# A change to a kernel

A Trainium2 kernel in Tile for eight cores. Each change is traced through the code before it is run; then its result is given, and at the end why.

## The inputs

From the reference program:

~~~python
kernel_name = 'mk_adaln_d1_jaxref_r8_e18a4b'
~~~

The reference program's inputs, by name, type and shape, before any split over the cores:

~~~text
L0_attn_x: bfloat16 [2, 1024, 256]
L0_attn_Wq: bfloat16 [256, 256]
L0_attn_Wk: bfloat16 [256, 256]
L0_attn_Wv: bfloat16 [256, 256]
L0_attn_Wg1: bfloat16 [256, 16]
L0_attn_Wg2: bfloat16 [16, 256]
L0_attn_bg2: bfloat16 [256]
L0_attn_Wgate: bfloat16 [256, 256]
L0_attn_norm_w: bfloat16 [16]
L0_attn_Wo: bfloat16 [256, 256]
L0_ffn_gate_w: bfloat16 [8, 256]
L0_ffn_expert_fc1: bfloat16 [8, 176, 256]
L0_ffn_expert_fc2: bfloat16 [8, 176, 256]
L0_ffn_expert_proj: bfloat16 [8, 256, 176]
L0_ffn_shared_fc1: bfloat16 [704, 256]
L0_ffn_shared_fc2: bfloat16 [704, 256]
L0_ffn_shared_proj: bfloat16 [256, 704]
L0_ffn_shared_gate_w: bfloat16 [1, 256]
L0_c: bfloat16 [2, 256]
L0_wmod: bfloat16 [256, 1536]
~~~

## The kernel

This version passes the check below. Parts that the changes do not touch are left out, as marked.

~~~python
import numpy as np
from concourse import bass, mybir
from concourse.kernels.custom_comms.operand import get_peer_info
from concourse.libnrt import PhysicalAddress, logical_to_physical_core_id
AF = mybir.ActivationFunctionType
ALU = mybir.AluOpType
AX = mybir.AxisListType
BF = mybir.dt.bfloat16
F32 = mybir.dt.float32
GROUPS = [list(range(8))]
EPS = 1e-5
C_ID = 0
C_U = 128
C_X0 = 256
C_X1 = 264
C_SU = 272
C_S1 = 400
C_BK = 528
C_RP = 656
C_CM = 784
C_ME = 848
C_N = 850
# ... lines 23 to 44 left out
def input_shard_spec():
    e = ("core_a", "core_b", "hbm")
    return {
        "L0_attn_x": ("core_a", ("core_b", "hbm"), None),
        "L0_c": ("core_a", None),
        "L0_ffn_expert_fc1": (e, None, None),
        "L0_ffn_expert_fc2": (e, None, None),
        "L0_ffn_expert_proj": (e, None, None),
    }
def _to_root(logical, node):
    def address(k):
        return PhysicalAddress.from_phys(logical_to_physical_core_id(k, node), node_id=node)
    return get_peer_info(address(logical), address(logical - logical % 8))
def kernel(tc, ins, outs):
# ... lines 59 to 63 left out
    V, S, T, G = nc.vector, nc.scalar, nc.tensor, nc.gpsimd
    ET = mybir.EngineType
    with tc.sbuf_pool(name="sb", bufs=1) as sb, tc.psum_pool(name="ps", bufs=6) as pp, \
            tc.psum_pool(name="pso", bufs=1) as po, tc.sbuf_pool(name="wk", bufs=4) as wk, \
            tc.tile_pool(name="dram", bufs=1, space=bass.MemoryType.DRAM) as dp, \
            tc.manual_schedule(engines={ET.PE, ET.Activation, ET.DVE, ET.Pool, ET.SP}):
        def ps(shape, name, dt=F32):
            return pp.tile(shape, dt, name=name, tag="ps")
        def sbt(shape, name, dt=BF):
            return sb.tile(shape, dt, name=name)
        mine = [sbt([128, 768], f"mine{i}") for i in range(2)]
        W = [sbt([128, 8, 768], f"W{i}") for i in range(2)]
        st = sbt([128, 66], "st", F32)
        ST = sbt([128, 8, 66], "ST", F32)
        yt = [sbt([128, 256], "y0"), sbt([128, 128], "y1a"), sbt([128, 128], "y1b")]
        YT = [sbt([128, 8, 256], f"Y{t}") for t in range(2)]
        with tc.collective(replica_groups=GROUPS, shared_outs=[W[0][:], W[1][:], ST[:], YT[0][:], YT[1][:]], sems=6) as cc:
            D = nc.sync
# ... lines 82 to 89 left out
            def wload(key, name, eng=D):
                t = sbt([128, 2, 256], name)
                eng.dma_start(out=t[:], in_=ins[key].rearrange("(k p) n -> p k n", p=128))
                return t
# ... lines 94 to 155 left out
            PD = po.tile([128, 512], F32, name="PD", tag="O0")
            def dummy(n, N=512, to=None):
                to = ps([128, 512], "PE") if to is None else to
                for _ in range(n):
                    T.matmul(to[:, 0:N], dm[:, 0:128], dm[:, 0:N], start=True, stop=True)
# ... lines 161 to 195 left out
            def modcol(b0, name):
                m = ps([128, 4], "pm")
                for j in range(4):
                    for k in range(2):
                        T.matmul(m[:, j:j + 1], wm[:, k, b0 + 128 * j:b0 + 128 * j + 128], sT[:, k:k + 1], start=(k == 0), stop=(k == 1))
                o = sbt([128, 4], name, F32)
                V.tensor_copy(out=o[:, 0:2], in_=m[:, 0:2])
                V.tensor_scalar(out=o[:, 2:4], in0=m[:, 2:4], scalar1=1.0, scalar2=None, op0=ALU.add)
                return o
# ... lines 205 to 224 left out
            xq = po.tile([128, 2, 256], BF, name="xq", tag="O1")
# ... lines 226 to 241 left out
            def ga_mm(i):
                gm = ps([128, 256], f"gm{i}")
                b0 = (512, 1280)[i]
                for k in range(2):
                    T.matmul(gm[:], sTb[:, k, :], wm[:, k, b0:b0 + 256], start=(k == 0), stop=(k == 1))
                return gm
            def ga_abs(i, gm):
                S.activation(ga_a[:, i, :], gm[:], AF.Abs, scale=2.0)
            def ga_mul(i, gm):
                V.tensor_scalar(out=ga_s[:, i, :], in0=gm[:], scalar1=0.0, scalar2=0.5, op0=ALU.is_ge, op1=ALU.subtract)
                V.scalar_tensor_tensor(out=gax[:, i, :], in0=ga_a[:, i, :], scalar=0.5, in1=ga_s[:, i, :], op0=ALU.max, op1=ALU.mult)
            kt = ps([128, 2, 256], "kt")
            for t in range(2):
                for k in range(2):
                    T.matmul(kt[:, t, :], hT[:, k, t * 128:t * 128 + 128], wk_[:, k, :], start=(k == 0), stop=(k == 1))
            vp = ps([128, 2, 256], "vp")
            for t in range(2):
                for k in range(2):
                    T.matmul(vp[:, t, :], hT[:, k, t * 128:t * 128 + 128], wv[:, k, :], start=(k == 0), stop=(k == 1))
            kT = po.tile([128, 2, 256], F32, name="kT", tag="O0")
# ... lines 262 to 264 left out
            gm0 = ga_mm(0)
            tA = ps([128, 768], "tA", BF)
            for i in range(2):
                for k in range(2):
                    T.transpose(tA[:, (2 * i + k) * 128:(2 * i + k) * 128 + 128], fA[:, i, k * 128:k * 128 + 128], idn)
            for k in range(2):
                T.transpose(tA[:, 512 + 128 * k:640 + 128 * k], pAB[:, k, 0:128], idn)
            for t in range(2):
                V.tensor_tensor(out=sp[:, t, :], in0=uu[:, t, :], in1=nz[t][:], op=ALU.max)
            S.copy(out=vt[:], in_=vp[:])
            for e in range(2):
                D.dma_start(out=Vd[64 * e:64 * e + 64], in_=vt[64 - 64 * e:128 - 64 * e])
            pid_s = nc.sync.partition_id()
            ga_abs(0, gm0)
            V.tensor_scalar(out=ga_s[:, 0, :], in0=gm0[:], scalar1=0.0, scalar2=0.5, op0=ALU.is_ge, op1=ALU.subtract)
            V.tensor_copy(out=mine[0][:], in_=tA[:])
            def v2(src, x):
                for e in range(2):
                    P = slice(64 * e, 64 * e + 64)
                    for t in range(2):
                        G.tensor_copy(out=V2[P, 2 * t + (e ^ x)].rearrange("p k (r q) -> p k r q", q=160)[:, :, :, 16 * e:16 * e + 16],
                                      in_=src[P, t].rearrange("p (k r e v) -> p k r e v", k=2, e=2, v=16)[:, :, :, e, :])
            v2(vt, 0)
            G.tensor_scalar(out=ga_a[:, 0, :], in0=ga_a[:, 0, :], scalar1=0.5, scalar2=None, op0=ALU.max)
            H = ps([128, 2, 256], "H")
            T.matmul(H[:, 0, :], ct[:, C_SU:C_SU + 128], sp[:, 0, :], start=True, stop=False)
            T.matmul(H[:, 0, :], ct[:, C_S1:C_S1 + 128], sp[:, 1, :], start=False, stop=True)
            T.matmul(H[:, 1, :], ct[:, C_SU:C_SU + 128], sp[:, 1, :], start=True, stop=True)
            gt = [ps([128, 264], f"gt{k}") for k in range(2)]
            Mp = ps([128, 68], "Mp")
            def gt_mm(k):
                for t in range(2):
                    T.matmul(gt[k][:, t * 128:t * 128 + 128], sp[:, t, k * 128:k * 128 + 128], ct[:, C_U:C_U + 128], start=True, stop=True)
                for t in range(2):
                    cx = C_X0 if t == 0 else C_X1
                    T.matmul(gt[k][:, 256:264], sp[:, t, k * 128:k * 128 + 128], ct[:, cx:cx + 8], start=(t == 0), stop=(t == 1))
            gt_mm(0)
            gt_mm(1)
            for k in range(2):
                for t in range(2):
                    T.matmul(Mp[:, 64 + k:65 + k], sp[:, t, k * 128:k * 128 + 128], ct[:, C_S1:C_S1 + 1], start=(t == 0), stop=(t == 1))
            T.matmul(Mp[:, 66:67], ct[0:16, C_RP:C_RP + 128], nw[:], start=True, stop=True)
            qT = po.tile([128, 2, 256], F32, name="qT", tag="O1")
            for m in range(2):
                for k in range(2):
                    T.matmul(qT[:, m, :], wq[:, k, m * 128:m * 128 + 128], hT[:, k, :], start=(k == 0), stop=(k == 1))
            tB = ps([128, 768], "tB", BF)
            for i in range(2):
                for k in range(2):
                    T.transpose(tB[:, (2 * i + k) * 128:(2 * i + k) * 128 + 128], fB[:, i, k * 128:k * 128 + 128], idn)
            for k in range(2):
                T.transpose(tB[:, 512 + 128 * k:640 + 128 * k], pAB[:, k, 128:256], idn)
            eH = sbt([128, 2, 256], "eH", F32)
            Ke = sbt([128, 2, 256], "Ke")
# ... lines 319 to 328 left out
            for k in range(2):
                S.activation(eN[:, k, :], gt[k][:, 0:256], AF.Exp, scale=-1.0)
            S.activation(st[:, 64:66], Mp[:, 64:66], AF.Exp)
            V.tensor_copy(out=nwf[:], in_=Mp[:, 66:67])
# ... lines 333 to 337 left out
            for k in range(2):
                S.activation(eG[:, k, :], gt[k][:], AF.Exp)
            S.copy(out=mine[1][:], in_=tB[:])
            V.tensor_tensor(out=Kh[:, 0, :], in0=kT[:, 0, :], in1=eN[:, 0, :], op=ALU.mult)
            V.tensor_tensor(out=Kh[:, 1, :], in0=kT[:, 1, :], in1=eN[:, 1, :], op=ALU.mult)
            V.tensor_tensor(out=st[:, 0:64].rearrange("p (k e v) -> p k e v", k=2, e=2), in0=Mp[:, 0:64].rearrange("p (k e v) -> p k e v", k=2, e=2),
                            in1=me[:].unsqueeze(1).unsqueeze(3).to_broadcast([128, 2, 2, 16]), op=ALU.mult)
            for e in range(2):
                V.tensor_scalar(out=Kz[:, :, :, e, :], in0=Kh[:].rearrange("p k (c l) -> p k c l", c=4), scalar1=me[:, e:e + 1], scalar2=None, op0=ALU.mult)
            fc = sbt([128, 6, 2, 2], "fc", F32)
            meb = me[:].unsqueeze(1).unsqueeze(1)
            for n0, c in ((0, 0), (3, 1), (5, 2)):
                G.tensor_tensor(out=fc[:, n0:n0 + 1], in0=eG[:, :, 256 + c:257 + c].rearrange("p k c -> p c k").unsqueeze(3).to_broadcast([128, 1, 2, 2]),
                                in1=meb.to_broadcast([128, 1, 2, 2]), op=ALU.mult)
            incS = cc.remote_dma_broadcast_einops(ST[:], st[:], remote_sem=cc.sems[1], repeat="R p f -> S p R f")
            incA = cc.remote_dma_broadcast_einops(W[0][:], mine[0][:], remote_sem=cc.sems[0], repeat="R p f -> S p R f")
            for n, p, c in ((1, 0, 1), (4, 3, 2), (2, 1, 2)):
                G.tensor_tensor(out=fc[:, n:n + 1], in0=fc[:, p:p + 1], in1=eG[:, :, 256 + c:257 + c].rearrange("p k c -> p c k").unsqueeze(3).to_broadcast([128, 1, 2, 2]), op=ALU.mult)
            v2(Vd, 1)
            kp = []
            for k in range(2):
                kp.append(ps([128, 2, 128], "kp", BF))
                for t in range(2):
                    T.transpose(kp[k][:, t, :], Kh[:, k, t * 128:t * 128 + 128], idn)
            KV1 = ps([128, 512], "KV1")
            m2p = KV1[:, 128:160]
            for j in range(4):
                for k in range(2):
                    T.matmul(m2p[:, j:j + 1], wm[:, k, 768 + 128 * j:896 + 128 * j], sT[:, k:k + 1], start=(k == 0), stop=(k == 1))
            for m in range(2):
                T.matmul(m2p[:, 4 + 9 * m:13 + 9 * m], gw[:, m * 128:m * 128 + 128], idn[0:9, 0:9], start=True, stop=True)
            gwm = sbt([128, 2, 9], "gwm", F32)
            m2 = sbt([128, 4], "m2", F32)
            V.tensor_tensor(out=Qh[:, 0, :], in0=qT[:, 0, :], in1=eG[:, 0, 0:256], op=ALU.mult)
            V.tensor_copy(out=m2[:, 0:2], in_=m2p[:, 0:2])
            V.tensor_scalar(out=m2[:, 2:4], in0=m2p[:, 2:4], scalar1=1.0, scalar2=None, op0=ALU.add)
            gwT = sbt([128, 2, 9], "gwT", F32)
            V.tensor_copy(out=gwT[:].rearrange("p k n -> p (k n)"), in_=m2p[:, 4:22])
            V.tensor_tensor(out=gwm[:], in0=gwT[:], in1=m2[:, 2:4].unsqueeze(2).to_broadcast([128, 2, 9]), op=ALU.mult)
            V.tensor_tensor(out=Qh[:, 1, :], in0=qT[:, 1, :], in1=eG[:, 1, 0:256], op=ALU.mult)
            Kt = sbt([128, 2, 256], "Kt")
            for k in range(2):
                S.copy(out=Kt[:, :, k * 128:k * 128 + 128], in_=kp[k][:])
            gp = ps([128, 2, 256], "gp")
            for m in range(2):
                for k in range(2):
                    T.matmul(gp[:, m, :], wgate[:, k, m * 128:m * 128 + 128], hT[:, k, :], start=(k == 0), stop=(k == 1))
            ge = sbt([128, 2, 256], "ge", F32)
            gb_ = sbt([128, 2, 256], "gb_")
            S.activation(ge[:], gp[:], AF.Relu, bias=c40[:])
            KV = [po.tile([128, 2, 2, 32], F32, name="KV0", tag="O0"), KV1[:, 0:128].rearrange("p (t k f) -> p t k f", t=2, k=2)]
            for cp in range(2):
                for t in range(2 - cp):
                    for k in range(2):
                        P = slice(64 * cp, 64 * cp + 64)
                        for r in range(4):
                            c0 = k * 128 + 32 * r
                            T.matmul(KV[cp][32 * r:32 * r + 32, t, k, :], Kt[P, t, c0:c0 + 32], vt[P, t, c0:c0 + 32], start=True, stop=True)
            dummy(2, N=256, to=KV1[:, 256:512])
            AT = [ps([128, 4, 2, 64], f"AT{r}") for r in range(4)]
            for k in range(2):
                for c in range(4):
                    for r in range(4):
                        T.matmul(AT[r][:, c, k, :], Kz[32 * r:32 * r + 32, k, c].rearrange("p e l -> p (e l)"),
                                 Qh[32 * r:32 * r + 32, k, 64 * c:64 * c + 64], start=True, stop=True)
            for j in (0, 2, 1):
                kv = KV[j % 2][:, j // 2].rearrange("p k (e v) -> p (k e) v", v=16)
                n0, m = (0, 3, 5)[j], 3 - j
                V.tensor_tensor(out=Sr[:, n0:n0 + m].rearrange("p c k (e v) -> p c (k e) v", v=16), in0=kv.unsqueeze(1).to_broadcast([128, m, 4, 16]),
                                in1=fc[:, n0:n0 + m].rearrange("p c k e -> p c (k e)").unsqueeze(3).to_broadcast([128, m, 4, 16]), op=ALU.mult)
            def split(dst, src):
                V.tensor_copy(out=dst[:, 0], in_=src)
                V.tensor_tensor(out=dst[:, 1], in0=src, in1=dst[:, 0], op=ALU.subtract)
            gwc = sbt([128, 2, 9], "gwc", F32)
            wgs = sbt([128, 2, 2, 9], "wgs")
            gws = sbt([128, 2, 2, 9], "gws")
            cm = ct[:, C_CM:C_CM + 64]
            Am = sbt([128, 4, 8, 64], "Am")
            Ae = sbt([128, 2, 8, 64], "Ae")
            cmb = cm.unsqueeze(1).to_broadcast([128, 8, 64])
            for r in (2, 3):
                S.copy(out=Ae[:, r - 2], in_=AT[r][:].rearrange("p c k l -> p (c k) l"))
            for r in (0, 1):
                V.tensor_tensor(out=Am[:, r], in0=AT[r][:].rearrange("p c k l -> p (c k) l"), in1=cmb, op=ALU.mult)
            for r in (2, 3):
                V.tensor_tensor(out=Am[:, r], in0=Ae[:, r - 2], in1=cmb, op=ALU.mult)
            S.activation(ge[:], ge[:], AF.Exp, scale=-1.0, bias=c40[:])
            S.activation(ge[:], ge[:], AF.Ln, bias=1.0)
            S.activation(gb_[:], ge[:], AF.Exp, scale=-1.0)
            gbr = sbt([128, 256], "gbr", F32)
            cc.wait_inc(cc.sems[1], incS, acquire=[ST[:]])
            G.tensor_copy(out=Tq[:, 1:4, :], in_=ST[:, bass.ds(gbase, 3), :])
            tq = sbt([128, 64], "tq", F32)
            for j in (2, 3):
                G.tensor_tensor(out=tq[:].rearrange("p (k f) -> p k f", k=2), in0=Tq[:, j - 1, 0:64].rearrange("p (k f) -> p k f", k=2),
                                in1=Tq[:, j, 64:66].unsqueeze(2).to_broadcast([128, 2, 32]), op=ALU.mult)
                G.tensor_tensor(out=Tq[:, j, 0:64], in0=Tq[:, j, 0:64], in1=tq[:], op=ALU.add)
            S0c = sbt([128, 4, 2, 32], "S0c")
            G.tensor_tensor(out=S0c[:], in0=Tq[:, bass.ds(gquart, 1), 0:64].rearrange("p o (k f) -> p o k f", k=2).to_broadcast([128, 4, 2, 32]),
                            in1=eG[:, :, 260:264].rearrange("p k c -> p c k").unsqueeze(3).to_broadcast([128, 4, 2, 32]), op=ALU.mult)
            wH = sbt([128, 320], "wH")
            wHr = sbt([64, 256], "wHr")
            wHp = sbt([128, 256], "wHp")
            uH = [sbt([128, 128], f"uh{t}") for t in range(2)]
            cb = [sbt([128, 128], f"cb{t}") for t in range(2)]
            G.tensor_tensor(out=gax[:, 0, :], in0=ga_a[:, 0, :], in1=ga_s[:, 0, :], op=ALU.mult)
            incB = cc.remote_dma_broadcast_einops(W[1][:], mine[1][:], remote_sem=cc.sems[2], repeat="R p f -> S p R f")
            wog = sbt([128, 2, 256], "wog")
            G.tensor_tensor(out=wog[:], in0=wo[:], in1=gax[:, 0:1, :].to_broadcast([128, 2, 256]), op=ALU.mult)
            G.memset(wH[:, 256:320], 0.0)
            for t in range(2):
                G.memset(cb[t][:], 0.0)
            G.memset(wHp[64:128], 0.0)
            for t in range(2):
                G.memset(uH[t][64:128], 0.0)
            O = [po.tile([128, 2, 128], F32, name=f"O{t}", tag=f"O{t}") for t in range(2)]
            def av(r):
                for c in range(4):
                    for k in range(2):
                        T.matmul(O[c % 2][:, k, 64 * (c // 2):64 * (c // 2) + 64], V2[:, c, k, 128 * r:128 * r + 128],
                                 Am[:, r, c * 2 + k, :], start=False, stop=False)
            def st_mm(L, c, start=False, stop=False):
                t, cp = c // 2, c % 2
                for k in range(2):
                    for r in range(4):
                        R = slice(32 * r, 32 * r + 32)
                        T.matmul(O[cp][R, k, 64 * t:64 * t + 64], L[R, k, :], Qh[R, k, 64 * c:64 * c + 64], start=(start and k == 0), stop=(stop and k == 1))
            for n, c in ((6, 0), (0, 1), (1, 2), (2, 3), (3, 2), (4, 3), (5, 3)):
                st_mm(Sr[:, n], c, start=(n in (6, 0)))
            av(0)
            gm1 = ga_mm(1)
            av(1)
            av(2)
            av(3)
            for c in range(4):
                st_mm(S0c[:, c], c, stop=(c >= 2))
            gc = KV1[:, 160:176]
            for k in range(2):
                T.matmul(gc[:, 0:9], onf[:], gwm[:, k, :], start=(k == 0), stop=(k == 1))
            gs = sbt([128, 2, 256], "gs")
            V.scalar_tensor_tensor(out=gs[:], in0=gp[:], scalar=nwf[:], in1=gb_[:], op0=ALU.mult, op1=ALU.mult)
            sq = sbt([128, 2, 2, 128], "sq")
            rr = sbt([128, 2, 2, 128], "rr", F32)
            rb = sbt([128, 2, 2, 128], "rb")
            og0 = sbt([128, 2, 2, 128], "og0")
            og = sbt([128, 2, 2, 128], "og")
            x1 = sbt([128, 2, 256], "x1", F32)
            xb = sbt([128, 2, 256], "xb")
            h2 = sbt([128, 2, 256], "h2")
            mv2 = sbt([128, 2, 2], "mv2", F32)
            rs2 = sbt([128, 2], "rs2", F32)
            krow = sbt([128, 9], "krow", F32)
            for t in range(2):
                S.activation(sq[:, t], O[t][:], AF.Square)
            def og0_mul(t):
                V.tensor_tensor(out=og0[:, t].rearrange("p k (u l) -> p k u l", u=2), in0=O[t][:].rearrange("p k (u l) -> p k u l", u=2),
                                in1=gs[:].rearrange("p k (u c l) -> p c k u l", u=2, c=2)[:, t], op=ALU.mult)
            ssl = []
            for t in range(2):
                og0_mul(t)
                ss = ps([128, 2, 128], "ss")
                ssl.append(ss)
                for k in range(2):
                    T.matmul(ss[:, k, :], ct[:, C_BK:C_BK + 128], sq[:, t, k, :], start=True, stop=True)
            for t in range(2):
                S.activation(rr[:, t], ssl[t][:], AF.Ln, bias=eps[:])
                S.activation(rb[:, t], rr[:, t], AF.Exp, scale=-0.5)
            ga_abs(1, gm1)
            S.copy(out=gbr[:], in_=gm1[:])
            G.tensor_scalar(out=ga_s[:, 1, :], in0=gbr[:], scalar1=0.0, scalar2=0.5, op0=ALU.is_ge, op1=ALU.subtract)
            G.tensor_scalar(out=ga_a[:, 1, :], in0=ga_a[:, 1, :], scalar1=0.5, scalar2=None, op0=ALU.max)
            dummy(1)
            wgT = ps([128, 2, 256], "wgT", BF)
            for k in range(2):
                for m in range(2):
                    T.transpose(wgT[:, m, k * 128:k * 128 + 128], wog[:, k, m * 128:m * 128 + 128], idn)
            wogT = sbt([128, 2, 256], "wogT")
            Atl = []
            b2 = sbt([128, 2, 6], "b2", F32)
            lgl = []
            def lg_mm(t):
                lg = KV1[:, 224 + 16 * t:240 + 16 * t]
                lgl.append(lg)
                n = 0
                for k in range(2):
                    for h in range(2):
                        T.matmul(lg[:, 0:9], og[:, t, k, :], wgs[:, h, k, :], start=(n == 0), stop=False)
                        T.matmul(lg[:, 0:9], xTr[:, k, t * 128:t * 128 + 128], gws[:, h, k, :], start=False, stop=(n == 3))
                        n += 1
            def x1_add(t):
                V.tensor_tensor(out=x1[:, t, :], in0=Atl[t][:], in1=xr[:, t, :], op=ALU.add)
            def x1_var(t):
                V.bn_aggr(out=mv2[:, t, :], in_=b2[:, t, :])
                if t == 0:
                    S.activation(rs2[:, 0:1], mv2[:, 0, 1:2], AF.Ln, bias=eps[:])
                    S.activation(rs2[:, 0:1], rs2[:, 0:1], AF.Exp, scale=-0.5)
                    S.preload_act_table_set("silu_and_others")
                else:
                    G.tensor_scalar(out=rs2[:, 1:2], in0=mv2[:, 1, 1:2], scalar1=EPS, scalar2=None, op0=ALU.add)
                    G.tensor_tensor(out=rs2[:, 1:2], in0=rs2[:, 1:2], in1=mhalf[:], op=ALU.pow)
            def post3(t):
                V.tensor_scalar(out=xb[:, t, :], in0=x1[:, t, :], scalar1=mv2[:, t, 0:1], scalar2=rs2[:, t:t + 1], op0=ALU.subtract, op1=ALU.mult)
            def post4a(t):
                hp = []
                if t == 1:
                    hp1b = po.tile([128, 2, 128], BF, name="hp1", tag="O1")
                for k in range(2):
                    hp.append(po.tile([128, 128], BF, name=f"hp{t}{k}", tag=f"O{k}") if t == 0 else hp1b[:, k, :])
                    T.transpose(hp[k] if t else hp[k][:], xb[:, t, k * 128:k * 128 + 128], idn)
                return hp
            def post4b(t, hp, ks=(0, 1)):
                for k in ks:
                    o = h2[:, k, t * 128:t * 128 + 128]
                    if t == 0:
                        V.tensor_scalar(out=o, in0=hp[k][:], scalar1=m2[:, 2 + k:3 + k], scalar2=m2[:, k:k + 1], op0=ALU.mult, op1=ALU.add)
                    else:
                        S.activation(o, hp[k], AF.Identity, scale=m2[:, 2 + k:3 + k], bias=m2[:, k:k + 1])
            def At_mm(t):
                V.tensor_tensor(out=og[:, t], in0=og0[:, t], in1=rb[:, t], op=ALU.mult)
                At = ps([128, 256], "At")
                Atl.append(At)
                for k in range(2):
                    T.matmul(At[:], og[:, t, k, :], wog[:, k, :], start=(k == 0), stop=(k == 1))
            dummy(1)
            V.tensor_tensor(out=gwc[:], in0=gwm[:], in1=gc[:, 0:9].unsqueeze(1).to_broadcast([128, 2, 9]), op=ALU.subtract)
            At_mm(0)
            V.tensor_copy(out=wogT[:], in_=wgT[:])
            V.tensor_copy(out=gws[:, 0], in_=gwc[:])
            x1_add(0)
            kr = KV1[:, 176:192]
            for k in range(2):
                T.matmul(kr[:, 0:9], m2[:, k:k + 1].to_broadcast([128, 128]), gwT[:, k, :], start=(k == 0), stop=(k == 1))
            dummy(1)
            At_mm(1)
            V.bn_stats(out=b2[:, 0, :], in_=x1[:, 0, :])
            V.tensor_tensor(out=gws[:, 1], in0=gwc[:], in1=gws[:, 0], op=ALU.subtract)
            x1_var(0)
            WG = KV1[:, 192:224].rearrange("p (m n) -> p m n", m=2)
            for m in range(2):
                n = 0
                for k in range(2):
                    for h in range(2):
                        T.matmul(WG[:, m, 0:9], wogT[:, k, m * 128:m * 128 + 128], gws[:, h, k, :], start=(n == 0), stop=(n == 3))
                        n += 1
            x1_add(1)
            V.tensor_copy(out=wgs[:, 0], in_=WG[:, :, 0:9])
            V.tensor_tensor(out=wgs[:, 1], in0=WG[:, :, 0:9], in1=wgs[:, 0], op=ALU.subtract)
            tHH = ps([128, 2, 256], "tHH", BF)
            tH = tHH[:, 0, :].rearrange("p (a f) -> p a f", f=64)
            for i in range(2):
                for k in range(2):
                    T.transpose(tH[:, 2 * i + k, :], fH[:, i, k * 128:k * 128 + 128], idn[0:64, 0:64])
            for k in range(2):
                T.transpose(tHH[0:64, 1, 128 * k:128 * k + 128], pH[:, k, :], idn)
            dummy(1)
            post3(0)
            hp0 = post4a(0)
            dummy(1)
            lg_mm(0)
            lg_mm(1)
            V.bn_stats(out=b2[:, 1, :], in_=x1[:, 1, :])
            post4b(0, hp0, (0,))
            x1_var(1)
            post4b(0, hp0, (1,))
            V.tensor_copy(out=krow[:], in_=kr[:, 0:9])
            G.tensor_tensor(out=gax[:, 1, :], in0=ga_a[:, 1, :], in1=ga_s[:, 1, :], op=ALU.mult)
            S.copy(out=wH[:, 0:256], in_=tHH[:, 0, :])
            S.copy(out=wHr[:], in_=tHH[0:64, 1, :])
            cc.wait_inc(cc.sems[0], incA, acquire=[W[0][:]])
            for r0 in (0, 4):
                G.tensor_tensor(out=W[0][:, r0:r0 + 4, 512:768], in0=W[0][:, r0:r0 + 4, 512:768],
                                in1=gax[:, 1:2, :].to_broadcast([128, 4, 256]), op=ALU.mult)
            cc.wait_inc(cc.sems[2], incB, acquire=[W[1][:]])
            for r0 in (0, 4):
                G.tensor_tensor(out=W[1][:, r0:r0 + 4, 512:768], in0=W[1][:, r0:r0 + 4, 512:768],
                                in1=gax[:, 1:2, :].to_broadcast([128, 4, 256]), op=ALU.mult)
            G.tensor_tensor(out=wHp[0:64], in0=wHr[:], in1=gax[0:64, 1, :], op=ALU.mult)
            combT = [sbt([16, 128], f"combT{t}") for t in range(2)]
            def w2(n, name, dt=F32):
                return [sbt([128, n], f"{name}{t}", dt) for t in range(2)]
            l9, m8, dd, th, den, ex, sm, mk = (w2(n, nm) for n, nm in ((9, "l9"), (8, "m8"), (8, "dd"), (9, "th"), (8, "den"), (8, "ex"), (1, "sm"), (8, "mk")))
            def rt_logits(t):
                V.scalar_tensor_tensor(out=l9[t][:], in0=lgl[t][:, 0:9], scalar=rs2[:, t:t + 1], in1=krow[:], op0=ALU.mult, op1=ALU.add)
                V.max(out=m8[t][:], in_=l9[t][:, 0:8])
            def rt_tanh(t):
                S.activation(th[t][:, 8:9], l9[t][:, 8:9], AF.Tanh, scale=0.5)
                V.tensor_tensor(out=dd[t][:], in0=l9[t][:, 0:8], in1=m8[t][:, 0:1].to_broadcast([128, 8]), op=ALU.subtract)
                S.activation(th[t][:, 0:8], dd[t][:], AF.Tanh, scale=0.5)
            def rt_mask(t):
                V.tensor_tensor(out=mk[t][:], in0=l9[t][:, 0:8], in1=m8[t][:, 1:2].to_broadcast([128, 8]), op=ALU.is_ge)
            def rt_den(t):
                V.tensor_scalar(out=den[t][:], in0=th[t][:, 0:8], scalar1=-1.0, scalar2=1.0, op0=ALU.mult, op1=ALU.add)
                V.tensor_scalar(out=cb[t][:, 8:16], in0=th[t][:, 8:9].to_broadcast([128, 8]), scalar1=0.5, scalar2=0.5, op0=ALU.mult, op1=ALU.add)
                V.reciprocal(out=den[t][:], in_=den[t][:])
            def rt_exp(t):
                V.scalar_tensor_tensor(out=ex[t][:], in0=th[t][:, 0:8], scalar=1.0, in1=den[t][:], op0=ALU.add, op1=ALU.mult)
            def rt_sum(t):
                V.tensor_reduce(out=sm[t][:], in_=ex[t][:], op=ALU.add, axis=AX.X)
                V.tensor_tensor(out=mk[t][:], in0=mk[t][:], in1=ex[t][:], op=ALU.mult)
                V.reciprocal(out=sm[t][:], in_=sm[t][:])
            def rt_comb(t):
                V.tensor_scalar(out=cb[t][:, 0:8], in0=mk[t][:], scalar1=sm[t][:], scalar2=None, op0=ALU.mult)
            def rt_out(t):
                ctp = po.tile([128, 128], BF, name="ctp", tag="O0")
                T.transpose(ctp[:], cb[t][:], idn)
                S.copy(out=combT[t][:], in_=ctp[0:16])
                D.dma_start(out=cbd[t], in_=combT[t][:])
            cbd = dp.tile([2, 16, 128], BF, name="cbd")
            MO = {}
            GR = [(0, 0), (0, 4), (1, 0), (1, 4)]
            def up(t, g, us):
                w, r0 = GR[g]
                hh = [ps([128, 4, 128], f"h{i}") for i in range(2)]
                def mm(i, j, k, start, stop):
                    T.matmul(hh[i][:, j, :], W[w][:, r0 + j, (2 * i + k) * 128:(2 * i + k) * 128 + 128], h2[:, k, t * 128:t * 128 + 128], start=start, stop=stop)
                if t == 0 and g == 0:
                    for k in range(2):
                        for i in range(2):
                            for j in range(4):
                                mm(i, j, k, k == 0 and j == 0, k == 1 and j == 3)
                else:
                    for i in range(2):
                        for j in range(4):
                            for k in range(2):
                                mm(i, j, k, k == 0, k == 1)
                s = wk.tile([128, 4, 128], BF, name="s", tag="s")
                S.activation(s[:], hh[0][:], AF.Silu)
                h = hh[1]
                if t == 1 and g >= 2:
                    h = wk.tile([128, 4, 128], BF, name="hs", tag="hs")
                us.append((s, h))
                return hh[1], h
            def u_mul(t, g, us):
                s, h = us[g]
                u = sbt([128, 4, 128], f"u{t}{g}")
                V.tensor_tensor(out=u[:], in0=s[:], in1=h[:], op=ALU.mult)
                us[g] = u
            def uph(t, us):
                h1 = ps([128, 2, 128], "h1h")
                for i in range(2):
                    for k in range(2):
                        T.matmul(h1[:, i, :], wH[:, (2 * i + k) * 64:(2 * i + k) * 64 + 128], h2[:, k, t * 128:t * 128 + 128], start=(k == 0), stop=(k == 1))
                s = wk.tile([64, 128], BF, name="sh", tag="sh")
                S.activation(s[:], h1[0:64, 0, :], AF.Silu)
                us.append((s, h1))
            def uh_mul(t, us):
                s, h1 = us[4]
                V.tensor_tensor(out=uH[t][0:64], in0=s[:], in1=h1[0:64, 1, :], op=ALU.mult)
                us[4] = uH[t]
            CB = [[sbt([128, 8, 128], f"CB{t}{w}") for w in range(2)] for t in range(2)]
            CBH = sbt([64, 2, 128], "CBH")
            def comb_load():
                for t in range(2):
                    D.dma_start(out=CB[t][0][:], in_=cbd[t, 0:8, :].unsqueeze(0).to_broadcast([128, 8, 128]))
                    D.dma_start(out=CB[t][1][0:48], in_=cbd[t, 0:8, :].unsqueeze(0).to_broadcast([48, 8, 128]))
                    D.dma_start(out=CB[t][1][48:128], in_=cbd[t, 8:16, :].unsqueeze(0).to_broadcast([80, 8, 128]))
                    D.dma_start(out=CBH[:, t, :], in_=cbd[t, 8:9, :].to_broadcast([64, 128]))
            def comb(t, g, us, E=V):
                w, r0 = GR[g]
                E.tensor_tensor(out=us[g][:], in0=us[g][:], in1=CB[t][w][:, r0:r0 + 4, :], op=ALU.mult)
            def combh(t, us):
                V.tensor_tensor(out=us[4][0:64], in0=us[4][0:64], in1=CBH[:, t, :], op=ALU.mult)
            PARTS = ((0, slice(0, 256)), (1, slice(0, 128)), (1, slice(128, 256)))
            def down(m, g, us, first=False, last=False):
                c = PARTS[m][1]
                if first:
                    MO[m] = po.tile([128, c.stop - c.start], F32, name=f"MO{m}", tag=f"O{(0, 1, 0)[m]}")
                if g == 4:
                    T.matmul(MO[m][:], us[4][:], wHp[:, c], start=first, stop=last)
                    return
                w, r0 = GR[g]
                for j in range(4):
                    T.matmul(MO[m][:], us[g][:, j, :], W[w][:, r0 + j, 512 + c.start:512 + c.stop], start=(first and j == 0), stop=(last and j == 3))
            od = out.rearrange("b t c -> (b t) c").rearrange("(r t u l) c -> t u l r c", t=2, u=2, l=64)
            def store(u, t):
                nc.sync.dma_start(out=od[t, u], in_=YT[u][64 * t:64 * t + 64])
            def fin(i):
                t, c = PARTS[i]
                V.tensor_tensor(out=yt[i][:], in0=MO[i][:], in1=x1[:, t, c], op=ALU.add)
            u0, u1 = [], []
            rt_logits(0)
            rt_tanh(0)
            rt_mask(0)
            up(0, 0, u0)
            rt_logits(1)
            rt_den(0)
            rt_tanh(1)
            rt_exp(0)
            rt_mask(1)
            rt_sum(0)
            rt_den(1)
            rt_comb(0)
            up(0, 1, u0)
            post3(1)
            up(0, 2, u0)
            rt_out(0)
            hp1 = post4a(1)
            post4b(1, hp1)
            u_mul(0, 0, u0)
            rt_exp(1)
            rt_sum(1)
            rt_comb(1)
            up(0, 3, u0)
            uph(0, u0)
            rt_out(1)
            comb_load()
            u_mul(0, 1, u0)
            u_mul(0, 2, u0)
            u_mul(0, 3, u0)
            uh_mul(0, u0)
            up(1, 0, u1)
            u_mul(1, 0, u1)
            up(1, 1, u1)
            u_mul(1, 1, u1)
            hc = up(1, 2, u1)
            S.copy(out=hc[1][:], in_=hc[0][:])
            comb(0, 0, u0)
            comb(0, 1, u0)
            u_mul(1, 2, u1)
            hc = up(1, 3, u1)
            S.copy(out=hc[1][:], in_=hc[0][:])
            uph(1, u1)
            comb(0, 2, u0)
# ... lines 761 to 791 left out
~~~

## The check

Each version is built for the chip and then run in the instruction-level simulator with its race detector on. The run must end, and the outputs must be finite and agree with the reference within bounds. A version can fail by a data race, a semaphore race, a deadlock, NaN or inf, wrong values, a read of memory that it has not written, or a refusal by the build. The simulator fills memory that was never written with NaN and refuses most reads of bytes that still belong to an earlier tile. Tile gives a tile its slot at its first write; tiles of one tag take their slots in the order in which the code first writes them, while other ready work may be reordered; a deadlock over slots is found when the kernel is built.

## Change 1, to the kernel above

~~~diff
--- before.py
+++ after.py
@@ -476,6 +476,7 @@
                 T.matmul(gc[:, 0:9], onf[:], gwm[:, k, :], start=(k == 0), stop=(k == 1))
             gs = sbt([128, 2, 256], "gs")
             V.scalar_tensor_tensor(out=gs[:], in0=gp[:], scalar=nwf[:], in1=gb_[:], op0=ALU.mult, op1=ALU.mult)
+            V.tensor_tensor(out=gwc[:], in0=gwm[:], in1=gc[:, 0:9].unsqueeze(1).to_broadcast([128, 2, 9]), op=ALU.subtract)
             sq = sbt([128, 2, 2, 128], "sq")
             rr = sbt([128, 2, 2, 128], "rr", F32)
             rb = sbt([128, 2, 2, 128], "rb")
@@ -483,7 +484,7 @@
             og = sbt([128, 2, 2, 128], "og")
             x1 = sbt([128, 2, 256], "x1", F32)
             xb = sbt([128, 2, 256], "xb")
-            h2 = sbt([128, 2, 256], "h2")
+            h2 = [sbt([128, 2, 128], f"h2{t}") for t in range(2)]
             mv2 = sbt([128, 2, 2], "mv2", F32)
             rs2 = sbt([128, 2], "rs2", F32)
             krow = sbt([128, 9], "krow", F32)
@@ -499,20 +500,22 @@
                 ssl.append(ss)
                 for k in range(2):
                     T.matmul(ss[:, k, :], ct[:, C_BK:C_BK + 128], sq[:, t, k, :], start=True, stop=True)
+            Atl = [ps([128, 256], "At")]
+            T.matmul(Atl[0][:], idn, xr[:, 0, :], start=True, stop=False)
+            kr = KV1[:, 176:192]
+            for k in range(2):
+                T.matmul(kr[:, 0:9], m2[:, k:k + 1].to_broadcast([128, 128]), gwT[:, k, :], start=(k == 0), stop=(k == 1))
             for t in range(2):
                 S.activation(rr[:, t], ssl[t][:], AF.Ln, bias=eps[:])
                 S.activation(rb[:, t], rr[:, t], AF.Exp, scale=-0.5)
             ga_abs(1, gm1)
-            S.copy(out=gbr[:], in_=gm1[:])
-            G.tensor_scalar(out=ga_s[:, 1, :], in0=gbr[:], scalar1=0.0, scalar2=0.5, op0=ALU.is_ge, op1=ALU.subtract)
-            G.tensor_scalar(out=ga_a[:, 1, :], in0=ga_a[:, 1, :], scalar1=0.5, scalar2=None, op0=ALU.max)
-            dummy(1)
             wgT = ps([128, 2, 256], "wgT", BF)
             for k in range(2):
                 for m in range(2):
                     T.transpose(wgT[:, m, k * 128:k * 128 + 128], wog[:, k, m * 128:m * 128 + 128], idn)
             wogT = sbt([128, 2, 256], "wogT")
-            Atl = []
+            Atl.append(ps([128, 256], "At"))
+            T.matmul(Atl[1][:], idn, xr[:, 1, :], start=True, stop=False)
             b2 = sbt([128, 2, 6], "b2", F32)
             lgl = []
             def lg_mm(t):
@@ -524,19 +527,20 @@
                         T.matmul(lg[:, 0:9], og[:, t, k, :], wgs[:, h, k, :], start=(n == 0), stop=False)
                         T.matmul(lg[:, 0:9], xTr[:, k, t * 128:t * 128 + 128], gws[:, h, k, :], start=False, stop=(n == 3))
                         n += 1
-            def x1_add(t):
-                V.tensor_tensor(out=x1[:, t, :], in0=Atl[t][:], in1=xr[:, t, :], op=ALU.add)
-            def x1_var(t):
+            def x1_stats(t):
+                V.bn_stats(out=b2[:, t, :], in_=Atl[t][:])
+            def x1_aggr(t):
                 V.bn_aggr(out=mv2[:, t, :], in_=b2[:, t, :])
+            def x1_rs(t):
                 if t == 0:
-                    S.activation(rs2[:, 0:1], mv2[:, 0, 1:2], AF.Ln, bias=eps[:])
+                    S.activation(rs2[:, 0:1], mv2[:, 0, 1:2], AF.Ln, bias=EPS)
                     S.activation(rs2[:, 0:1], rs2[:, 0:1], AF.Exp, scale=-0.5)
                     S.preload_act_table_set("silu_and_others")
                 else:
                     G.tensor_scalar(out=rs2[:, 1:2], in0=mv2[:, 1, 1:2], scalar1=EPS, scalar2=None, op0=ALU.add)
                     G.tensor_tensor(out=rs2[:, 1:2], in0=rs2[:, 1:2], in1=mhalf[:], op=ALU.pow)
             def post3(t):
-                V.tensor_scalar(out=xb[:, t, :], in0=x1[:, t, :], scalar1=mv2[:, t, 0:1], scalar2=rs2[:, t:t + 1], op0=ALU.subtract, op1=ALU.mult)
+                V.tensor_scalar(out=xb[:, t, :], in0=(x1[:, 1, :] if t else Atl[0][:]), scalar1=mv2[:, t, 0:1], scalar2=rs2[:, t:t + 1], op0=ALU.subtract, op1=ALU.mult)
             def post4a(t):
                 hp = []
                 if t == 1:
@@ -547,31 +551,26 @@
                 return hp
             def post4b(t, hp, ks=(0, 1)):
                 for k in ks:
-                    o = h2[:, k, t * 128:t * 128 + 128]
+                    o = h2[t][:, k, :]
                     if t == 0:
                         V.tensor_scalar(out=o, in0=hp[k][:], scalar1=m2[:, 2 + k:3 + k], scalar2=m2[:, k:k + 1], op0=ALU.mult, op1=ALU.add)
                     else:
                         S.activation(o, hp[k], AF.Identity, scale=m2[:, 2 + k:3 + k], bias=m2[:, k:k + 1])
             def At_mm(t):
                 V.tensor_tensor(out=og[:, t], in0=og0[:, t], in1=rb[:, t], op=ALU.mult)
-                At = ps([128, 256], "At")
-                Atl.append(At)
-                for k in range(2):
-                    T.matmul(At[:], og[:, t, k, :], wog[:, k, :], start=(k == 0), stop=(k == 1))
+                for k in range(2):
+                    T.matmul(Atl[t][:], og[:, t, k, :], wog[:, k, :], start=False, stop=(k == 1))
             dummy(1)
-            V.tensor_tensor(out=gwc[:], in0=gwm[:], in1=gc[:, 0:9].unsqueeze(1).to_broadcast([128, 2, 9]), op=ALU.subtract)
             At_mm(0)
             V.tensor_copy(out=wogT[:], in_=wgT[:])
             V.tensor_copy(out=gws[:, 0], in_=gwc[:])
-            x1_add(0)
-            kr = KV1[:, 176:192]
-            for k in range(2):
-                T.matmul(kr[:, 0:9], m2[:, k:k + 1].to_broadcast([128, 128]), gwT[:, k, :], start=(k == 0), stop=(k == 1))
-            dummy(1)
-            At_mm(1)
-            V.bn_stats(out=b2[:, 0, :], in_=x1[:, 0, :])
+            V.tensor_copy(out=krow[:], in_=kr[:, 0:9])
             V.tensor_tensor(out=gws[:, 1], in0=gwc[:], in1=gws[:, 0], op=ALU.subtract)
-            x1_var(0)
+            x1_stats(0)
+            S.copy(out=x1[:, 0, :], in_=Atl[0][:])
+            S.copy(out=gbr[:], in_=gm1[:])
+            G.tensor_scalar(out=ga_s[:, 1, :], in0=gbr[:], scalar1=0.0, scalar2=0.5, op0=ALU.is_ge, op1=ALU.subtract)
+            G.tensor_scalar(out=ga_a[:, 1, :], in0=ga_a[:, 1, :], scalar1=0.5, scalar2=None, op0=ALU.max)
             WG = KV1[:, 192:224].rearrange("p (m n) -> p m n", m=2)
             for m in range(2):
                 n = 0
@@ -579,9 +578,12 @@
                     for h in range(2):
                         T.matmul(WG[:, m, 0:9], wogT[:, k, m * 128:m * 128 + 128], gws[:, h, k, :], start=(n == 0), stop=(n == 3))
                         n += 1
-            x1_add(1)
+            At_mm(1)
+            x1_aggr(0)
             V.tensor_copy(out=wgs[:, 0], in_=WG[:, :, 0:9])
+            x1_rs(0)
             V.tensor_tensor(out=wgs[:, 1], in0=WG[:, :, 0:9], in1=wgs[:, 0], op=ALU.subtract)
+            post3(0)
             tHH = ps([128, 2, 256], "tHH", BF)
             tH = tHH[:, 0, :].rearrange("p (a f) -> p a f", f=64)
             for i in range(2):
@@ -589,20 +591,16 @@
                     T.transpose(tH[:, 2 * i + k, :], fH[:, i, k * 128:k * 128 + 128], idn[0:64, 0:64])
             for k in range(2):
                 T.transpose(tHH[0:64, 1, 128 * k:128 * k + 128], pH[:, k, :], idn)
-            dummy(1)
-            post3(0)
-            hp0 = post4a(0)
-            dummy(1)
             lg_mm(0)
             lg_mm(1)
-            V.bn_stats(out=b2[:, 1, :], in_=x1[:, 1, :])
+            hp0 = post4a(0)
+            dummy(2)
+            x1_stats(1)
+            x1_aggr(1)
             post4b(0, hp0, (0,))
-            x1_var(1)
+            x1_rs(1)
             post4b(0, hp0, (1,))
-            V.tensor_copy(out=krow[:], in_=kr[:, 0:9])
             G.tensor_tensor(out=gax[:, 1, :], in0=ga_a[:, 1, :], in1=ga_s[:, 1, :], op=ALU.mult)
-            S.copy(out=wH[:, 0:256], in_=tHH[:, 0, :])
-            S.copy(out=wHr[:], in_=tHH[0:64, 1, :])
             cc.wait_inc(cc.sems[0], incA, acquire=[W[0][:]])
             for r0 in (0, 4):
                 G.tensor_tensor(out=W[0][:, r0:r0 + 4, 512:768], in0=W[0][:, r0:r0 + 4, 512:768],
@@ -611,7 +609,6 @@
             for r0 in (0, 4):
                 G.tensor_tensor(out=W[1][:, r0:r0 + 4, 512:768], in0=W[1][:, r0:r0 + 4, 512:768],
                                 in1=gax[:, 1:2, :].to_broadcast([128, 4, 256]), op=ALU.mult)
-            G.tensor_tensor(out=wHp[0:64], in0=wHr[:], in1=gax[0:64, 1, :], op=ALU.mult)
             combT = [sbt([16, 128], f"combT{t}") for t in range(2)]
             def w2(n, name, dt=F32):
                 return [sbt([128, n], f"{name}{t}", dt) for t in range(2)]
@@ -620,7 +617,8 @@
                 V.scalar_tensor_tensor(out=l9[t][:], in0=lgl[t][:, 0:9], scalar=rs2[:, t:t + 1], in1=krow[:], op0=ALU.mult, op1=ALU.add)
                 V.max(out=m8[t][:], in_=l9[t][:, 0:8])
             def rt_tanh(t):
-                S.activation(th[t][:, 8:9], l9[t][:, 8:9], AF.Tanh, scale=0.5)
+                if t:
+                    S.activation(th[t][:, 8:9], l9[t][:, 8:9], AF.Tanh, scale=0.5)
                 V.tensor_tensor(out=dd[t][:], in0=l9[t][:, 0:8], in1=m8[t][:, 0:1].to_broadcast([128, 8]), op=ALU.subtract)
                 S.activation(th[t][:, 0:8], dd[t][:], AF.Tanh, scale=0.5)
             def rt_mask(t):
@@ -649,7 +647,7 @@
                 w, r0 = GR[g]
                 hh = [ps([128, 4, 128], f"h{i}") for i in range(2)]
                 def mm(i, j, k, start, stop):
-                    T.matmul(hh[i][:, j, :], W[w][:, r0 + j, (2 * i + k) * 128:(2 * i + k) * 128 + 128], h2[:, k, t * 128:t * 128 + 128], start=start, stop=stop)
+                    T.matmul(hh[i][:, j, :], W[w][:, r0 + j, (2 * i + k) * 128:(2 * i + k) * 128 + 128], h2[t][:, k, :], start=start, stop=stop)
                 if t == 0 and g == 0:
                     for k in range(2):
                         for i in range(2):
@@ -676,7 +674,7 @@
                 h1 = ps([128, 2, 128], "h1h")
                 for i in range(2):
                     for k in range(2):
-                        T.matmul(h1[:, i, :], wH[:, (2 * i + k) * 64:(2 * i + k) * 64 + 128], h2[:, k, t * 128:t * 128 + 128], start=(k == 0), stop=(k == 1))
+                        T.matmul(h1[:, i, :], wH[:, (2 * i + k) * 64:(2 * i + k) * 64 + 128], h2[t][:, k, :], start=(k == 0), stop=(k == 1))
                 s = wk.tile([64, 128], BF, name="sh", tag="sh")
                 S.activation(s[:], h1[0:64, 0, :], AF.Silu)
                 us.append((s, h1))
@@ -716,30 +714,35 @@
                 V.tensor_tensor(out=yt[i][:], in0=MO[i][:], in1=x1[:, t, c], op=ALU.add)
             u0, u1 = [], []
             rt_logits(0)
+            S.activation(th[0][:, 8:9], l9[0][:, 8:9], AF.Tanh, scale=0.5)
+            S.copy(out=x1[:, 1, :], in_=Atl[1][:])
             rt_tanh(0)
+            S.copy(out=wH[:, 0:256], in_=tHH[:, 0, :])
             rt_mask(0)
             up(0, 0, u0)
             rt_logits(1)
             rt_den(0)
             rt_tanh(1)
+            S.copy(out=wHr[:], in_=tHH[0:64, 1, :])
+            G.tensor_tensor(out=wHp[0:64], in0=wHr[:], in1=gax[0:64, 1, :], op=ALU.mult)
             rt_exp(0)
             rt_mask(1)
             rt_sum(0)
             rt_den(1)
             rt_comb(0)
             up(0, 1, u0)
+            rt_out(0)
+            rt_exp(1)
             post3(1)
+            rt_sum(1)
+            rt_comb(1)
             up(0, 2, u0)
-            rt_out(0)
+            rt_out(1)
             hp1 = post4a(1)
             post4b(1, hp1)
             u_mul(0, 0, u0)
-            rt_exp(1)
-            rt_sum(1)
-            rt_comb(1)
             up(0, 3, u0)
             uph(0, u0)
-            rt_out(1)
             comb_load()
             u_mul(0, 1, u0)
             u_mul(0, 2, u0)
~~~

### Trace

**Step 1. The diff in order.**
- `gwc` subtract moves up to just after `gs` (DVE; reads the `gc` columns of `KV1`).
- `h2` becomes two tiles `h2[t]` of [128, 2, 128].
- `Atl[0]`, tag `ps`, is created early and opened by an identity matmul on `xr[:, 0, :]`. The `kr` matmuls move up. One `dummy(1)` and the `gbr`/`ga_s`/`ga_a` trio leave this place.
- `Atl[1]` opens after `wgT`.
- `x1_add`/`x1_var` become `x1_stats`, `x1_aggr`, `x1_rs`. One `Ln` takes `bias=EPS`. `post3(0)` reads `Atl[0]`.
- `At_mm` accumulates with `start=False`. `krow`, `x1[:, 0]`, `gbr` and the Pool pair are re-placed.
- `At_mm(1)` moves after `WG`; `post3(0)` moves up; `lg_mm` precedes `post4a(0)`; dummies merge into `dummy(2)`.
- The `wH`, `wHr`, `wHp` and `x1[:, 1]` writes move into the routing section. The first `th[0][:, 8:9]` is hoisted.
- `rt_out(1)`, `rt_exp(1)`, `rt_sum(1)` and `rt_comb(1)` move earlier.

**Step 2. Does the seeded accumulation give x1?** The seed is `T.matmul(Atl[0][:], idn, xr[:, 0, :], start=True, stop=False)`, that is idn.T @ xr = xr. Then k=0 and k=1 add `og @ wog` with `start=False`, closing at k=1. The sum is the old `Atl + xr`. The seed passes through the PE, which is the seeding the Trainium skill's PSUM page calls safe. While the group is open, other `start=True` matmuls hit `KV1` (kr, WG), `wgT`, `Atl[1]` and `PE`. A start clears only its own 2 KiB bank, and each tile has its own bank, so the group's bits survive.

**Step 3. Is `xr` legal as a moving operand?** Its creation is left out. `sbt` defaults to BF, and `wload` moves inputs into BF tiles through `nc.sync`. HWDGE cannot cast, so those inputs are already bf16. `xTr` multiplies bf16 `gws`, and `xq` is a BF transpose target. All of this points to a bf16 `xr`, but the line itself cannot be read.

**Step 4. Do the `KV1` groups clear each other?** `gc` finishes k=0,1 before `kr` starts. `kr` finishes before `WG`, and each `WG` m-group runs n=0..3 without a break. `lg_mm(0)` and `lg_mm(1)` are each closed before the next. Columns are 160:176, 176:192, 192:224, 224:240 and 240:256, all disjoint. Cleared bits leave the data in place, so `krow` and `gwc` read intact values. PE against DVE on this bank is serialised by the tile dependencies: the `kr` write waits for `gwc`, whose inputs `gwm` and `gc` come earlier. No cycle there.

**Step 5. Can the six `ps` slots deadlock?** Before this region the holders are `KV1`, `gp` and four `AT`.
- `gm1`, `ss0`, `ss1`, `At0` and `wgT` follow. They need `gp` and the `AT` tiles gone; their readers are `gs`, the `Am` multiplies and the `Ae` copies, all earlier. Total with `KV1`: 6.
- `At1` needs a seventh tile's place. `ss0` frees after the `Ln` into `rr[:, 0]`, which waits only for PE work already issued.
- The remaining `dummy(1)` takes the place of `ss1`, freed by the `Ln` into `rr[:, 1]`.
- `gm1` now lives until `S.copy(out=gbr[:], in_=gm1[:])`, behind `S.copy(out=x1[:, 0, :], ...)`. That waits for `At_mm(0)`, which comes after this dummy. The dummy needs `ss1`, not `gm1`, so the loop does not close.
- `tHH` takes the finished dummy's place. `dummy(2)` finds `wgT` free after the `wogT` copy, or `gm1`.

**Step 6. Slots in the expert section.** At `up(0, 0)` the holders are `KV1`, `At1` and `tHH`, so three are free and two are taken. ACT order is tanh, copy `x1[:, 1]`, tanh, copy `wH`, Silu. None waits for a later PE instruction. For `up(0, 1)` one slot is free, and `h0` frees after its Silu; `At1`, `KV1` (after `rt_logits(1)`) and `tHH` (after `wHr`) free as well. At `up(0, 2)` two `h1` tiles are held, and four slots suffice. `u_mul(0, 0)` runs before `up(0, 3)`. At `uph` three `h1` plus one `h1h` fit.

**Step 7. The `O0`/`O1` tags.** The order is now `hp00`(O0), `hp01`(O1), `ctp`(O0), `ctp`(O0), `hp1`(O1). The second `ctp` waits for the copy into `combT[0]`; that ACT copy precedes it. `rt_out(1)` needs `cb[1]`, written by `rt_comb(1)`, which is issued on DVE before `u_mul(0, 0)`; its DVE predecessors do not wait on `up(0, 2)`. `hp1` waits only for `post4b(0)`. Closed.

**Step 8. Moved reads and their writers.**
- `post3(0)` needs `mv2[:, 0]` (`x1_aggr(0)`) and `rs2[:, 0:1]` (`x1_rs(0)`), both issued above it.
- `post3(1)` reads `x1[:, 1]`, copied after `rt_logits(0)`, well above. `fin` reads `x1`, both halves written.
- `lg_mm` reads `wgs` and `og[:, 1]`, both issued before it.
- `gax[:, 1]` needs `ga_s[:, 1]` and `ga_a[:, 1]`, whose Pool ops are above it. `gbr` still comes before `ga_s`.
- `uph(0)` reads `wH`, written before `up(0, 0)`; columns 256:320 have their memset.
- `wHp[0:64]` is written after `wHr` and `gax`, before any printed call of `down`.
- `rt_den(0)` reads `th[0][:, 8:9]`, from the hoisted tanh.

Each true dependency has its writer first.

**Step 9. Engines and banks.** `x1_stats` and `post3(0)` read one PSUM input on DVE, and the copies are on ACT. Pool touches only SBUF: `gbr`, `ga_a`, `wHr`. ACT and DVE both read `Atl[0]`; two such reads could collide on a bank, but the tile tracker serialises two engines on one bank.

**Step 10. Is `bias=EPS` accepted?** Everywhere else a constant bias other than 1.0 is a tile: `eps[:]`, `c40[:]`. `bias=1.0` is passed as a number. The ScalarE page states that scale and bias may be immediates or pointer operands, so the instruction allows it. Whether the builder takes any number cannot be read from the code. Numerically it equals `eps`, whose fill is left out but whose use is the same.

**Step 11. `h2` split.** Writers use `h2[t][:, k, :]`; the readers `up` and `uph` use the same names, 128 columns each. Total bytes are unchanged. The tail (761 to 791) is unseen; the printed users are all converted.

**Step 12. Weighing.** No ordering, slot or bit fault was found. The riskiest access is the open accumulation in `Atl`, closed by its own bank and the `start=True` seed. The residual risk is a build refusal over `bias=EPS` or the dtype of `xr`. The forecast is a pass.

Verdict before the run: it passes the check (chance of passing: 73 in 100).

### Result

The version passed the check.

## Why change 1 passed

A near version read memory that it had not written, or went out of bounds:

~~~text
concourse.bass_interp.WorkerFailure: Worker process crashed during simulation: 3 (exit code 1), 4 (exit code 1), 5 (exit code 1), 6 (exit code 1), 7 (exit code 1)
Worker 3 raised RuntimeError: Attempt to read data for sbuf tensor wHr_541 (id: 91) accessed memory that's uninitialized
(The other workers' errors are in this exception's `raised`, and on stderr.)
~~~

From that version to this one:

~~~diff
--- before.py
+++ after.py
@@ -610,5 +610,4 @@
                 G.tensor_tensor(out=W[1][:, r0:r0 + 4, 512:768], in0=W[1][:, r0:r0 + 4, 512:768],
                                 in1=gax[:, 1:2, :].to_broadcast([128, 4, 256]), op=ALU.mult)
-            G.tensor_tensor(out=wHp[0:64], in0=wHr[:], in1=gax[0:64, 1, :], op=ALU.mult)
             combT = [sbt([16, 128], f"combT{t}") for t in range(2)]
             def w2(n, name, dt=F32):
@@ -726,4 +725,5 @@
             rt_tanh(1)
             S.copy(out=wHr[:], in_=tHH[0:64, 1, :])
+            G.tensor_tensor(out=wHp[0:64], in0=wHr[:], in1=gax[0:64, 1, :], op=ALU.mult)
             rt_exp(0)
             rt_mask(1)
~~~

The move of `wH`, `wHr` and `wHp` could most easily have broken. Change 1 takes `S.copy(out=wHr[:], in_=tHH[0:64, 1, :])` out of the block before the `W` multiplies and puts it after `rt_tanh(1)`. Its only printed reader is `G.tensor_tensor(out=wHp[0:64], in0=wHr[:], in1=gax[0:64, 1, :], op=ALU.mult)`. Here that multiply stands directly below the copy, so Tile records a read after a write and Pool waits for the ACT copy.

The near version left the multiply in its old place, after the `W[1]` loop and well above the moved copy. When Tile traced it, nothing had written `wHr`, so there was no dependency to make. The message names this: `Attempt to read data for sbuf tensor wHr_541 (id: 91) accessed memory that's uninitialized`. The two versions differ in that one line's position. The deciding rule comes from the task's check (a read of memory never written fails) and from the code order; the message confirms it.

The `Atl` seeding also holds: `start=True` on the `idn` matmul, `start=False` in `At_mm`, one bank each.

On a chip. No chip run of this version is shown, and a pass in the simulator leaves that open.

The trace in hindsight. The forecast was right. Step 8 decided it: "`wHp[0:64]` is written after `wHr` and `gax`" is exactly the order that the near version lacks. Step 12 called `Atl` the riskiest access; the near run points to `wHr` instead, though step 8 had closed it.

Two steps hold small slips that leave the forecast as it was. Step 2 lists `WG` among the starts inside the open group, but `At_mm(0)` closes `Atl[0]` before `WG`; only the group of `Atl[1]` is still open there. Step 5 calls the readers of `gp` and `AT` all earlier, but `gs` stands below `gm1` in the code, and the Relu that also reads `gp` is left out; `gm1` needs only one freed `AT` slot, and `gs` does come before both `ss` tiles. The recounts agree: six `ps` slots with `KV1`, `gm1`, two `ss`, `At` and `wgT`; `At1` seventh; `KV1` columns 160 to 256 disjoint.

Step 3 rested on the left-out creation of `xr` and on the default engine of `wload`, which its left-out calls may override, and step 10 on unseen builder behaviour. The pass settles that the identity matmul on `xr` and `bias=EPS` are accepted and give results within bounds. The left-out tail is settled too, as it ran.

To carry over. When a producer copy such as the one into `wHr` moves down past other code, find every reader of that tile and check that each still follows it in traced order; Tile makes no wait for a write that comes later.
